# A change to a kernel

A Trainium2 kernel in Tile for eight cores. Each change is traced through the code before it is run; then its result is given, and at the end why.

## The inputs

From the reference program:

~~~python
kernel_name = 'mk_seq_postln_d1_jaxref_r8_254fb9'
_drawn_inputs = setup_float32
def setup_float32(seed: int=0):
    np.random.seed(seed)
    _w = jnp.asarray
    def _L0_attn_setup():
        import jax, jax.numpy as jnp
        import numpy as np
        NUM_HEADS = 16
        HIDDEN = 128
        HEAD = HIDDEN // NUM_HEADS
        key = jax.random.key(0)
        k1, k2 = jax.random.split(key)
        embeddings = jax.random.normal(k1, (4, 256, HIDDEN), dtype=jnp.float32)
        w_qkv = jax.random.normal(k2, (HIDDEN, 3 * HIDDEN), dtype=jnp.float32) * (1.0 / np.sqrt(HIDDEN))
        return {'embeddings': embeddings, 'w_qkv': w_qkv}
    _L0_attn_in = _L0_attn_setup()
    def _L0_ffn_setup():
        import jax, jax.numpy as jnp
        import numpy as np
        B, S, D = (2, 64, 128)
        E, K, I = (16, 8, 128)
        I_SH = 128
        ROUTE_SCALE = 2.826
        key = jax.random.key(0)
        ks = jax.random.split(key, 8)
        s = 0.02
        return {'x': jax.random.normal(ks[0], (B, S, D), dtype=jnp.float32), 'gate_w': jax.random.normal(ks[1], (E, D), dtype=jnp.float32) * s, 'expert_bias': jnp.zeros((E,), dtype=jnp.float32), 'w_gate': jax.random.normal(ks[2], (E, I, D), dtype=jnp.float32) * s, 'w_up': jax.random.normal(ks[3], (E, I, D), dtype=jnp.float32) * s, 'w_down': jax.random.normal(ks[4], (E, D, I), dtype=jnp.float32) * s, 'shared_gate_w': jax.random.normal(ks[5], (I_SH, D), dtype=jnp.float32) * s, 'shared_up_w': jax.random.normal(ks[6], (I_SH, D), dtype=jnp.float32) * s, 'shared_down_w': jax.random.normal(ks[7], (D, I_SH), dtype=jnp.float32) * s}
    _L0_ffn_in = _L0_ffn_setup()
    _d = {'L0_attn_embeddings': _L0_attn_in['embeddings'], 'L0_attn_w_qkv': _L0_attn_in['w_qkv'], 'L0_ffn_gate_w': _L0_ffn_in['gate_w'], 'L0_ffn_expert_bias': _L0_ffn_in['expert_bias'], 'L0_ffn_w_gate': _L0_ffn_in['w_gate'], 'L0_ffn_w_up': _L0_ffn_in['w_up'], 'L0_ffn_w_down': _L0_ffn_in['w_down'], 'L0_ffn_shared_gate_w': _L0_ffn_in['shared_gate_w'], 'L0_ffn_shared_up_w': _L0_ffn_in['shared_up_w'], 'L0_ffn_shared_down_w': _L0_ffn_in['shared_down_w']}
    _x0 = _d['L0_attn_embeddings']
    _d['L0_attn_embeddings'] = jax.random.normal(jax.random.fold_in(jax.random.key(0), 1), (8, 512, 128), dtype=_x0.dtype)
    del _x0
    return _d
def setup_float32(seed=0):
    import zlib
    import numpy as np
    out = dict(_drawn_inputs(seed))
    spreads = {'L0_ffn_expert_bias': (0.0, 0.8)}
    factors = {'L0_ffn_gate_w': 8.0,
     'L0_ffn_w_gate': 8.0,
     'L0_ffn_w_up': 8.0,
     'L0_ffn_w_down': 8.0,
     'L0_ffn_shared_gate_w': 8.0,
     'L0_ffn_shared_up_w': 8.0,
     'L0_ffn_shared_down_w': 8.0}
    for name, (base, spread) in spreads.items():
        noise = np.random.default_rng([zlib.crc32(name.encode()), seed]).standard_normal(out[name].shape)
        drawn = base * np.exp(spread * noise) if base else spread * noise
        out[name] = jnp.asarray(drawn.astype(out[name].dtype))
    for name, factor in factors.items():
        out[name] = (out[name] * factor).astype(out[name].dtype)
    return out
def setup_inputs():
    return {k: jnp.asarray(v).astype(jnp.bfloat16) for k, v in setup_float32(0).items()}
~~~

## The kernel

This version passes the check below.

~~~python
import numpy as np
import concourse.bass as bass
import concourse.tile as tile
from concourse import mybir
BF = mybir.dt.bfloat16
F32 = mybir.dt.float32
ALU = mybir.AluOpType
ACTF = mybir.ActivationFunctionType
ENG = mybir.EngineType
D = 128
NB = 4
H = 16
HD = 8
E = 16
NT = 32
SCALE = 1.0 / float(np.sqrt(128.0))
ROUTE_SCALE = 2.826
EPS = 1e-5
def input_shard_spec():
    return {"L0_attn_embeddings": (("core_a", "core_b", "hbm"), None, None)}
def kernel(tc, ins, outs):
    nc = tc.nc
    x_in = ins["L0_attn_embeddings"]
    out = outs[0]
    with (
        tc.sbuf_pool(name="const", bufs=1) as cp,
        tc.sbuf_pool(name="work", bufs=2) as wp,
        tc.sbuf_pool(name="pexp", bufs=4) as pp,
        tc.psum_pool(name="psS", bufs=2) as psS,
        tc.psum_pool(name="psC", bufs=2) as psC,
        tc.psum_pool(name="psM", bufs=2) as psM,
        tc.tile_pool(name="dram", bufs=1, space=bass.MemoryType.DRAM) as dp,
        tc.manual_schedule(),
    ):
        x_tok = cp.tile([128, NB, D], BF, name="x_tok")
        nc.sync.dma_start(out=x_tok[:], in_=x_in[0, :, :].rearrange("(p b) d -> p b d", b=NB))
        wqkv = cp.tile([128, 3 * D], BF, name="wqkv")
        nc.scalar.dma_start(out=wqkv[:], in_=ins["L0_attn_w_qkv"][:, :])
        nc.scalar.preload_act_table_set("exp_and_others")
        mask_np = np.zeros((128, H), np.float32)
        for p in range(128):
            mask_np[p, p // HD] = 1.0
        mask_t = nc.inline_tensor(mask_np, name="hmask")
        mask = cp.tile([128, H], F32, name="mask")
        nc.sync.dma_start(out=mask[:], in_=mask_t[:, :])
        wT = {nm: cp.tile([128, E + 1, 128], BF, name="wT" + nm) for nm in "ugd"}
        for nm, key, skey in (
            ("u", "L0_ffn_w_up", "L0_ffn_shared_up_w"),
            ("g", "L0_ffn_w_gate", "L0_ffn_shared_gate_w"),
            ("d", "L0_ffn_w_down", "L0_ffn_shared_down_w"),
        ):
            nc.sync.dma_start_transpose(out=wT[nm][:, 0:E, :].rearrange("p e i -> p (e i)"), in_=ins[key][:, :, :].rearrange("e i d -> (e i) d"))
            nc.sync.dma_start_transpose(out=wT[nm][:, E, :], in_=ins[skey][:, :])
        gw = cp.tile([16, D], BF, name="gw")
        nc.sync.dma_start(out=gw[:], in_=ins["L0_ffn_gate_w"][:, :])
        ebias16 = cp.tile([128, E], BF, name="ebias16")
        nc.sync.dma_start(out=ebias16[:], in_=ins["L0_ffn_expert_bias"][:].partition_broadcast(128))
        zt = cp.tile([128, 512], BF, name="zt")
        nc.vector.memset(zt[:], 0.0)
        idf = cp.tile([128, 128], F32, name="idf")
        idb = cp.tile([128, 128], BF, name="idb")
        mhalf = cp.tile([128, 1], F32, name="mhalf")
        nc.gpsimd.memset(idf[:], 1.0)
        nc.gpsimd.affine_select(
            out=idf[:], in_=idf[:], pattern=[[-1, 128]], compare_op=ALU.is_equal,
            fill=0.0, base=0, channel_multiplier=1,
        )
        nc.vector.tensor_copy(out=idb[:], in_=idf[:])
        nc.vector.memset(mhalf[:], -0.5)
        vaug = cp.tile([128, NB, H, HD + 1], BF, name="vaug")
        nc.vector.memset(vaug[:], 1.0)
        warm = psC.tile([128, 512], F32, tag="c", name="warm")
        for i in range(5):
            nc.tensor.matmul(warm[:], lhsT=zt[:, 0:128], rhs=zt[:], start=True, stop=True)
        xt_ps = psM.tile([128, 512], BF, tag="m", name="xt_ps")
        for b in range(NB):
            nc.tensor.transpose(xt_ps[:, b * 128:(b + 1) * 128], x_tok[:, b, :], idb[:])
        xT = cp.tile([128, 512], BF, name="xT")
        nc.vector.tensor_copy(out=xT[:], in_=xt_ps[:])
        q_ps = psM.tile([128, 512], F32, tag="m", name="q_ps")
        nc.tensor.matmul(q_ps[:, 0:128], lhsT=wqkv[:, 0:D], rhs=xT[:, 0:128], start=True, stop=True)
        k_ps = psC.tile([128, 512], F32, tag="c", name="k_ps")
        nc.tensor.matmul(k_ps[:], lhsT=wqkv[:, D:2 * D], rhs=xT[:], start=True, stop=True)
        q2_ps = psS.tile([128, 512], F32, tag="S", name="q2_ps")
        nc.tensor.matmul(q2_ps[:, 128:512], lhsT=wqkv[:, 0:D], rhs=xT[:, 128:512], start=True, stop=True)
        v_ps = psM.tile([128, NB, D], F32, tag="m", name="v_ps")
        for b in range(NB):
            nc.tensor.matmul(v_ps[:, b, :], lhsT=xT[:, b * 128:(b + 1) * 128], rhs=wqkv[:, 2 * D:3 * D], start=True, stop=True)
        kT = cp.tile([128, 512], BF, name="kT")
        qT = cp.tile([128, 512], BF, name="qT")
        kTm = [cp.tile([128, 512], BF, name=f"kTm{h}") for h in range(H)]
        nc.vector.tensor_copy(out=qT[:, 0:128], in_=q_ps[:, 0:128])
        nc.vector.tensor_scalar_mul(kTm[0][:], k_ps[:], mask[:, 0:1])
        nc.scalar.activation(kTm[1][:], k_ps[:], ACTF.Copy, scale=mask[:, 1:2])
        nc.scalar.activation(kT[:], k_ps[:], ACTF.Copy)
        POOLH = (7, 9, 11, 12, 13, 14, 15)
        def kmask(h):
            eng = nc.gpsimd if h in POOLH else nc.vector
            eng.tensor_scalar(kTm[h][:], kT[:], mask[:, h:h + 1], None, ALU.mult)
        for h in range(2, H):
            if h not in (8, 10):
                kmask(h)
        gwT = cp.tile([128, 16], F32, name="gwT")
        ebias = cp.tile([128, E], F32, name="ebias")
        x1 = [cp.tile([128, D], F32, name=f"x1_{b}") for b in range(NB)]
        x1T = [cp.tile([128, 128], BF, name=f"x1T{b}") for b in range(NB)]
        uc = [cp.tile([128, E + 1, 128], BF, name=f"uc{b}") for b in range(NB)]
        us = {b: cp.tile([128, E, 128], BF, name=f"us{b}") for b in (1, 2)}
        cb = [cp.tile([128, E, 128], BF, name=f"cb{b}") for b in range(NB)]
        SENDS = ((0, 1), (2,), (3,))
        mine = [cp.tile([128, len(g) * D], BF, name=f"mine{k}") for k, g in enumerate(SENDS)]
        every = [cp.tile([128, 8, len(g) * D], BF, name=f"every{k}") for k, g in enumerate(SENDS)]
        cdram = dp.tile([NB, E, 128], BF, name="cdram")
        wt_cur = {}
        def wt_tr(nm, e0, n, first, last, base, tot):
            if first:
                wt_cur["ps"] = psM.tile([128, tot, 128], BF, tag="m", name="wt_ps")
            ps = wt_cur["ps"]
            for i in range(n):
                nc.tensor.transpose(ps[:, e0 - base + i, :], raw[nm][:, e0 + i, :], idb[:])
            if last:
                nc.vector.tensor_copy(out=wT[nm][:, base:base + tot, :], in_=ps[:])
        S_tiles, P_tiles, ctxs = {}, {}, {}
        def emit_S(n):
            b, t = divmod(n, 8)
            S = psS.tile([128, 2, NB, 128], F32, tag="S", name="S")
            S_tiles[n] = S
            for ii in range(2):
                for kb in range(NB):
                    nc.tensor.matmul(
                        S[:, ii, kb, :], lhsT=kTm[2 * t + ii][:, kb * 128:(kb + 1) * 128],
                        rhs=qT[:, b * 128:(b + 1) * 128], start=True, stop=True,
                    )
        def emit_exp(n):
            P = pp.tile([128, 2, NB, 128], BF, tag="P", name="P")
            P_tiles[n] = P
            nc.scalar.activation(P[:], S_tiles[n][:], ACTF.Exp, scale=SCALE)
        def emit_ctx(n):
            b, t = divmod(n, 8)
            if t == 0:
                ctxs[b] = psC.tile([128, H, HD + 1], F32, tag="c", name="ctx")
            P = P_tiles.pop(n)
            for ii in range(2):
                for kb in range(NB):
                    nc.tensor.matmul(
                        ctxs[b][:, 2 * t + ii, :], lhsT=P[:, ii, kb, :], rhs=vaug[:, kb, 2 * t + ii, :],
                        start=(t == 0 and ii == 0 and kb == 0),
                        stop=(t == 7 and ii == 1 and kb == NB - 1),
                        skip_group_check=True,
                    )
        st_ = {}
        def rstd_of(mv):
            ve = wp.tile([128, 1], F32, tag="ve", name="ve")
            nc.gpsimd.tensor_scalar(ve[:], mv[:, 1:2], EPS, None, ALU.add)
            r = wp.tile([128, 1], F32, tag="r", name="rstd")
            nc.gpsimd.tensor_tensor(r[:], ve[:], mhalf[:], ALU.pow)
            return r
        def ln1_a(b):
            ctx = ctxs[b]
            rec = wp.tile([128, H], F32, tag="rec", name="rec")
            nc.vector.reciprocal(rec[:], ctx[:, :, HD])
            at = wp.tile([128, H, HD], F32, tag="at", name="at")
            nc.vector.tensor_tensor(at[:], ctx[:, :, 0:HD], rec[:].unsqueeze(2).broadcast_to([128, H, HD]), ALU.mult)
            y = wp.tile([128, D], F32, tag="y", name="y")
            nc.vector.tensor_tensor(y[:], at[:].rearrange("p h d -> p (h d)"), x_tok[:, b, :], ALU.add)
            st = wp.tile([128, 6], F32, tag="st", name="st")
            nc.vector.bn_stats(st[:], y[:])
            mv = wp.tile([128, 2], F32, tag="mv", name="mv")
            nc.vector.bn_aggr(mv[:], st[:])
            r = rstd_of(mv)
            st_[b] = dict(y=y, mv=mv, r=r)
        def ln1_b(b):
            s = st_[b]
            eng = nc.vector if b == 3 else nc.gpsimd
            eng.tensor_scalar(x1[b][:], s["y"][:], s["mv"][:, 0:1], s["r"][:], ALU.subtract, ALU.mult)
        def ln1_c(b):
            xp = psM.tile([128, 128], F32, tag="m", name="xp")
            nc.tensor.transpose(xp[:], x1[b][:], idf[:])
            x1Tf = wp.tile([128, 128], F32, tag="x1Tf", name="x1Tf")
            nc.vector.tensor_copy(out=x1Tf[:], in_=xp[:])
            if b == 3:
                nc.vector.tensor_copy(out=x1T[b][:], in_=xp[:])
            else:
                nc.gpsimd.tensor_copy(out=x1T[b][:], in_=x1Tf[:])
            st_[b]["x1Tf"] = x1Tf
        def gate_a(b):
            gp = psM.tile([128, E], F32, tag="m", name="gp")
            nc.tensor.matmul(gp[:], lhsT=st_[b]["x1Tf"][:], rhs=gwT[:], start=True, stop=True)
            st_[b]["gp"] = gp
        def gate_b(b, silu):
            gp = st_[b]["gp"]
            s = wp.tile([128, E], F32, tag="s", name="s")
            ex = wp.tile([128, E], F32, tag="ex", name="ex")
            e1 = wp.tile([128, E], F32, tag="e1", name="e1")
            if not silu:
                nc.scalar.activation(ex[:], gp[:], ACTF.Exp, scale=-1.0)
                nc.vector.tensor_scalar_add(e1[:], ex[:], 1.0)
                nc.vector.reciprocal(s[:], e1[:])
            else:
                nc.vector.tensor_scalar_add(e1[:], gp[:], 1e-12)
                nc.scalar.activation(ex[:], e1[:], ACTF.Silu)
                rg = wp.tile([128, E], F32, tag="rg", name="rg")
                nc.vector.reciprocal(rg[:], e1[:])
                nc.vector.tensor_tensor(s[:], ex[:], rg[:], ALU.mult)
            sel = wp.tile([128, E], F32, tag="sel", name="sel")
            nc.vector.tensor_tensor(sel[:], s[:], ebias[:], ALU.add)
            m8 = wp.tile([128, 8], F32, tag="m8", name="m8")
            nc.vector.max(m8[:], sel[:])
            rep = wp.tile([128, E], F32, tag="rep", name="rep")
            nc.vector.match_replace(rep[:], m8[:], sel[:], -3.0e38)
            w = wp.tile([128, E], F32, tag="w", name="w")
            sw = wp.tile([128, 1], F32, tag="sw", name="sw")
            nc.vector.scalar_tensor_tensor(w[:], rep[:], -2.9e38, s[:], ALU.is_lt, ALU.mult, accum_out=sw[:])
            rs = wp.tile([128, 1], F32, tag="rs", name="rs")
            nc.vector.reciprocal(rs[:], sw[:])
            c = wp.tile([128, E], BF, tag="c", name="c")
            nc.vector.tensor_scalar(c[:], w[:], rs[:], ROUTE_SCALE, ALU.mult, ALU.mult)
            st_[b]["c"] = c
        def gate_c(b):
            ct = psM.tile([16, 128], BF, tag="m", name="ct")
            nc.tensor.transpose(ct[:], st_[b]["c"][:], idb[:])
            cT = wp.tile([16, 128], BF, tag="cT", name="cT")
            nc.vector.tensor_copy(out=cT[:], in_=ct[:])
            nc.sync.dma_start(out=cdram[b, :, :], in_=cT[:])
            nc.sync.dma_start(
                out=cb[b][:], in_=cdram[b, :, :].rearrange("e t -> (e t)").partition_broadcast(128)
            )
        def up_mm(b, e0):
            n = 4 if e0 < E else 1
            ps = psM.tile([128, n, 128], F32, tag="m", name="u_ps")
            for i in range(n):
                nc.tensor.matmul(ps[:, i, :], lhsT=wT["u"][:, e0 + i, :], rhs=x1T[b][:], start=True, stop=True)
            return ps
        def up(b, e0):
            ps = up_mm(b, e0)
            if e0 == E:
                nc.vector.tensor_copy(out=uc[b][:, E:E + 1, :], in_=ps[:])
            elif b in us:
                nc.vector.tensor_copy(out=us[b][:, e0:e0 + 4, :], in_=ps[:])
            else:
                nc.vector.tensor_tensor(uc[b][:, e0:e0 + 4, :], ps[:], cb[b][:, e0:e0 + 4, :], ALU.mult)
        def ucmul(b, e0, n, eng):
            eng.tensor_tensor(uc[b][:, e0:e0 + n, :], us[b][:, e0:e0 + n, :], cb[b][:, e0:e0 + n, :], ALU.mult)
        def gwt():
            gw_ps = psM.tile([128, 16], BF, tag="m", name="gw_ps")
            nc.tensor.transpose(gw_ps[:], gw[:], idb[0:16, 0:16])
            nc.vector.tensor_copy(out=gwT[:], in_=gw_ps[:])
            nc.vector.tensor_copy(out=ebias[:], in_=ebias16[:])
        fill = {n: [] for n in range(NT + 1)}
        fill[0].append(lambda: (kmask(8), nc.vector.tensor_copy(out=qT[:, 128:512], in_=q2_ps[:, 128:512])))
        fill[1].append(lambda: kmask(10))
        fill[8].insert(0, gwt)
        def at_step(n, f):
            fill[min(n, NT)].append(f)
        for b in range(3):
            n0 = 8 * (b + 1)
            at_step(n0, lambda b=b: (ln1_a(b), ln1_b(b)))
            at_step(n0 + 3, lambda b=b: ln1_c(b))
            at_step(n0 + 4, lambda b=b: gate_a(b))
            at_step(n0 + 5, lambda b=b: gate_b(b, False))
            if b < 2:
                at_step(n0 + 8, lambda b=b: gate_c(b))
        for k, e0 in enumerate((0, 4, 8, 12, 16)):
            at_step((20, 21, 22, 23, 24)[k], lambda e0=e0: up(1, e0))
            at_step((25, 26, 27, 28, 29)[k], lambda e0=e0: up(0, e0))
        at_step(30, lambda: up(2, 0))
        at_step(31, lambda: (up(2, 4), ucmul(1, 0, 4, nc.gpsimd), ucmul(1, 4, 4, nc.gpsimd)))
        FF = []
        for b in range(NB):
            FF += [(b, 0, 8), (b, 8, 8), (b, 16, 1)]
        g_t, sg_t, h_t, y_t = {}, {}, {}, {}
        def emit_g(m):
            b, e0, n = FF[m]
            if n == 8:
                g = psS.tile([128, n, 128], F32, tag="S", name="g")
            else:
                g = psM.tile([128, n, 128], F32, tag="m", name="g1")
            for i in range(n):
                nc.tensor.matmul(g[:, i, :], lhsT=wT["g"][:, e0 + i, :], rhs=x1T[b][:], start=True, stop=True)
            g_t[m] = g
        def emit_silu(m):
            b, e0, n = FF[m]
            sg = wp.tile([128, n, 128], BF, tag=f"sg{n}", name="sg", bufs=3)
            nc.scalar.activation(sg[:], g_t[m][:], ACTF.Silu)
            sg_t[m] = sg
        def emit_h(m):
            b, e0, n = FF[m]
            h = wp.tile([128, n, 128], BF, tag=f"h{n}", name="h")
            nc.vector.tensor_tensor(h[:], sg_t[m][:], uc[b][:, e0:e0 + n, :], ALU.mult)
            h_t[m] = h
        def emit_d(m):
            b, e0, n = FF[m]
            if e0 == 0:
                y_t[b] = psC.tile([128, D], F32, tag="c", name="yp")
            for i in range(n):
                e = e0 + i
                nc.tensor.matmul(y_t[b][:], lhsT=h_t[m][:, i, :], rhs=wT["d"][:, e, :], start=(e == 0), stop=False)
            if n == 1:
                nc.tensor.matmul(y_t[b][:], lhsT=idf[:], rhs=x1[b][:], start=False, stop=True)
        def ln2(b):
            z = y_t[b]
            st = wp.tile([128, 6], F32, tag="st", name="st2")
            nc.vector.bn_stats(st[:], z[:])
            mv = wp.tile([128, 2], F32, tag="mv", name="mv2")
            nc.vector.bn_aggr(mv[:], st[:])
            st_[b] = dict(mv=mv, r=rstd_of(mv))
        def ln2_b(b):
            mv, r = st_[b]["mv"], st_[b]["r"]
            k = [i for i, g in enumerate(SENDS) if b in g][0]
            j = SENDS[k].index(b)
            nc.vector.tensor_scalar(mine[k][:, j * D:(j + 1) * D], y_t[b][:], mv[:, 0:1], r[:], ALU.subtract, ALU.mult)
        cb3 = {}
        def gate_c3():
            pass
        def h3(e0):
            m = 9 if e0 < 8 else 10
            ps = up_mm(3, e0)
            o = e0 % 8
            hp = wp.tile([128, 4, 128], BF, tag="hp", name="hp")
            nc.vector.tensor_tensor(hp[:], sg_t[m][:, o:o + 4, :], ps[:], ALU.mult)
            cbp = psM.tile([128, 4, 128], BF, tag="m", name="cbp")
            for i in range(4):
                c = st_[3]["c"]
                nc.tensor.transpose(cbp[:, i, :], c[:, e0 + i:e0 + i + 1].broadcast_to([128, 128]), idb[:])
            if o == 0:
                h_t[m] = wp.tile([128, 8, 128], BF, tag="h8", name="h")
            nc.vector.tensor_tensor(h_t[m][:, o:o + 4, :], hp[:], cbp[:], ALU.mult)
            if e0 == 0:
                y_t[3] = psC.tile([128, D], F32, tag="c", name="yp")
            for i in range(4):
                e = e0 + i
                nc.tensor.matmul(y_t[3][:], lhsT=h_t[m][:, o + i, :], rhs=wT["d"][:, e, :], start=(e == 0), stop=False)
        emit_S(0)
        for n in range(NT):
            emit_exp(n)
            if n == 0:
                nc.vector.tensor_copy(
                    out=vaug[:, :, :, 0:HD], in_=v_ps[:].rearrange("p b (h d) -> p b h d", h=H)
                )
            if n + 1 < NT:
                emit_S(n + 1)
            else:
                emit_g(0)
            if n >= 1:
                emit_ctx(n - 1)
            for f in fill[n]:
                f()
        emit_ctx(NT - 1)
        ln1_a(3)
        emit_silu(0)
        emit_g(1)
        up(2, 8)
        up(2, 12)
        ln1_b(3)
        ln1_c(3)
        gate_c(2)
        emit_silu(1)
        emit_g(2)
        gate_a(3)
        emit_silu(2)
        emit_h(0)
        gate_b(3, True)
        emit_d(0)
        emit_g(3)
        emit_g(4)
        emit_silu(3)
        up(2, 16)
        ucmul(1, 8, 4, nc.gpsimd)
        ucmul(1, 12, 4, nc.gpsimd)
        gate_c3()
        emit_h(1)
        emit_d(1)
        emit_silu(4)
        emit_h(2)
        emit_g(5)
        emit_d(2)
        emit_silu(5)
        emit_h(3)
        emit_g(6)
        emit_d(3)
        ln2(0)
        emit_silu(6)
        emit_h(4)
        emit_g(7)
        emit_d(4)
        emit_h(5)
        emit_d(5)
        ln2_b(0)
        emit_silu(7)
        emit_g(8)
        emit_silu(8)
        emit_g(9)
        emit_silu(9)
        ln2(1)
        ucmul(2, 0, 8, nc.vector)
        emit_h(6)
        emit_d(6)
        ln2_b(1)
        ucmul(2, 8, 8, nc.vector)
        emit_h(7)
        emit_d(7)
        emit_g(10)
        emit_silu(10)
        emit_h(8)
        emit_d(8)
        up(3, 16)
        emit_g(11)
        emit_silu(11)
        h3(0)
        h3(4)
        ln2(2)
        h3(8)
        h3(12)
        ln2_b(2)
        emit_h(11)
        emit_d(11)
        ln2(3)
        ln2_b(3)
        with tc.collective(replica_groups=[list(range(8))], shared_outs=[e[:] for e in every], sems=3) as cc:
            for k, g in enumerate(SENDS):
                recv = cc.sems[k]
                inc = cc.remote_dma_broadcast_einops(every[k][:], mine[k][:], remote_sem=recv, repeat="R p f -> S p R f")
                cc.wait_inc(recv, inc, acquire=[every[k][:]])
        ov = out.rearrange("r (p b) d -> p r b d", b=NB)
        for k, g in enumerate(SENDS):
            for half in range(2):
                eng = nc.sync if half == 0 else nc.scalar
                rs = slice(4 * half, 4 * half + 4)
                eng.dma_start(
                    out=ov[:, rs, g[0]:g[0] + len(g), :],
                    in_=every[k][:, rs, :].rearrange("p r (b d) -> p r b d", d=D),
                )
~~~

## The check

Each version is built for the chip and then run in the instruction-level simulator with its race detector on. The run must end, and the outputs must be finite and agree with the reference within bounds. A version can fail by a data race, a semaphore race, a deadlock, NaN or inf, wrong values, a read of memory that it has not written, or a refusal by the build. The simulator fills memory that was never written with NaN and refuses most reads of bytes that still belong to an earlier tile. Tile gives a tile its slot at its first write; tiles of one tag take their slots in the order in which the code first writes them, while other ready work may be reordered; a deadlock over slots is found when the kernel is built.

## Change 1, to the kernel above

~~~diff
--- before.py
+++ after.py
@@ -6,7 +6,6 @@
 F32 = mybir.dt.float32
 ALU = mybir.AluOpType
 ACTF = mybir.ActivationFunctionType
-ENG = mybir.EngineType
 D = 128
 NB = 4
 H = 16
@@ -16,6 +15,7 @@
 SCALE = 1.0 / float(np.sqrt(128.0))
 ROUTE_SCALE = 2.826
 EPS = 1e-5
+SENDS = ((0, 1), (2,), (3,))
 def input_shard_spec():
     return {"L0_attn_embeddings": (("core_a", "core_b", "hbm"), None, None)}
 def kernel(tc, ins, outs):
@@ -32,30 +32,36 @@
         tc.tile_pool(name="dram", bufs=1, space=bass.MemoryType.DRAM) as dp,
         tc.manual_schedule(),
     ):
-        x_tok = cp.tile([128, NB, D], BF, name="x_tok")
-        nc.sync.dma_start(out=x_tok[:], in_=x_in[0, :, :].rearrange("(p b) d -> p b d", b=NB))
+        xT = cp.tile([128, 512], BF, name="xT")
+        nc.sync.dma_start_transpose(out=xT[:], in_=x_in[0, :, :])
         wqkv = cp.tile([128, 3 * D], BF, name="wqkv")
         nc.scalar.dma_start(out=wqkv[:], in_=ins["L0_attn_w_qkv"][:, :])
-        nc.scalar.preload_act_table_set("exp_and_others")
         mask_np = np.zeros((128, H), np.float32)
         for p in range(128):
             mask_np[p, p // HD] = 1.0
         mask_t = nc.inline_tensor(mask_np, name="hmask")
         mask = cp.tile([128, H], F32, name="mask")
-        nc.sync.dma_start(out=mask[:], in_=mask_t[:, :])
+        nc.scalar.dma_start(out=mask[:], in_=mask_t[:, :])
+        nc.scalar.preload_act_table_set("exp_and_others")
+        x_tok = cp.tile([128, NB, D], BF, name="x_tok")
+        gw = cp.tile([16, D], BF, name="gw")
+        ebias16 = cp.tile([128, E], BF, name="ebias16")
         wT = {nm: cp.tile([128, E + 1, 128], BF, name="wT" + nm) for nm in "ugd"}
         for nm, key, skey in (
             ("u", "L0_ffn_w_up", "L0_ffn_shared_up_w"),
             ("g", "L0_ffn_w_gate", "L0_ffn_shared_gate_w"),
             ("d", "L0_ffn_w_down", "L0_ffn_shared_down_w"),
         ):
-            nc.sync.dma_start_transpose(out=wT[nm][:, 0:E, :].rearrange("p e i -> p (e i)"), in_=ins[key][:, :, :].rearrange("e i d -> (e i) d"))
+            nc.sync.dma_start_transpose(
+                out=wT[nm][:, 0:E, :].rearrange("p e i -> p (e i)"),
+                in_=ins[key][:, :, :].rearrange("e i d -> (e i) d"),
+            )
             nc.sync.dma_start_transpose(out=wT[nm][:, E, :], in_=ins[skey][:, :])
-        gw = cp.tile([16, D], BF, name="gw")
-        nc.sync.dma_start(out=gw[:], in_=ins["L0_ffn_gate_w"][:, :])
-        ebias16 = cp.tile([128, E], BF, name="ebias16")
-        nc.sync.dma_start(out=ebias16[:], in_=ins["L0_ffn_expert_bias"][:].partition_broadcast(128))
-        zt = cp.tile([128, 512], BF, name="zt")
+            if nm == "u":
+                nc.sync.dma_start(out=x_tok[:], in_=x_in[0, :, :].rearrange("(b p) d -> p b d", p=128))
+                nc.sync.dma_start(out=gw[:], in_=ins["L0_ffn_gate_w"][:, :])
+                nc.sync.dma_start(out=ebias16[:], in_=ins["L0_ffn_expert_bias"][:].partition_broadcast(128))
+        zt = cp.tile([128, 128], BF, name="zt")
         nc.vector.memset(zt[:], 0.0)
         idf = cp.tile([128, 128], F32, name="idf")
         idb = cp.tile([128, 128], BF, name="idb")
@@ -69,19 +75,16 @@
         nc.vector.memset(mhalf[:], -0.5)
         vaug = cp.tile([128, NB, H, HD + 1], BF, name="vaug")
         nc.vector.memset(vaug[:], 1.0)
-        warm = psC.tile([128, 512], F32, tag="c", name="warm")
-        for i in range(5):
-            nc.tensor.matmul(warm[:], lhsT=zt[:, 0:128], rhs=zt[:], start=True, stop=True)
-        xt_ps = psM.tile([128, 512], BF, tag="m", name="xt_ps")
-        for b in range(NB):
-            nc.tensor.transpose(xt_ps[:, b * 128:(b + 1) * 128], x_tok[:, b, :], idb[:])
-        xT = cp.tile([128, 512], BF, name="xT")
-        nc.vector.tensor_copy(out=xT[:], in_=xt_ps[:])
-        q_ps = psM.tile([128, 512], F32, tag="m", name="q_ps")
+        warm = psM.tile([128, 128], F32, tag="m", name="warm")
+        def warmup(n):
+            for i in range(n):
+                nc.tensor.matmul(warm[:], lhsT=zt[:], rhs=zt[:], start=True, stop=True)
+        warmup(20)
+        q_ps = psC.tile([128, 512], F32, tag="c", name="q_ps")
         nc.tensor.matmul(q_ps[:, 0:128], lhsT=wqkv[:, 0:D], rhs=xT[:, 0:128], start=True, stop=True)
-        k_ps = psC.tile([128, 512], F32, tag="c", name="k_ps")
+        k_ps = psS.tile([128, 512], F32, tag="S", name="k_ps")
         nc.tensor.matmul(k_ps[:], lhsT=wqkv[:, D:2 * D], rhs=xT[:], start=True, stop=True)
-        q2_ps = psS.tile([128, 512], F32, tag="S", name="q2_ps")
+        q2_ps = psC.tile([128, 512], F32, tag="c", name="q2_ps")
         nc.tensor.matmul(q2_ps[:, 128:512], lhsT=wqkv[:, 0:D], rhs=xT[:, 128:512], start=True, stop=True)
         v_ps = psM.tile([128, NB, D], F32, tag="m", name="v_ps")
         for b in range(NB):
@@ -93,35 +96,21 @@
         nc.vector.tensor_scalar_mul(kTm[0][:], k_ps[:], mask[:, 0:1])
         nc.scalar.activation(kTm[1][:], k_ps[:], ACTF.Copy, scale=mask[:, 1:2])
         nc.scalar.activation(kT[:], k_ps[:], ACTF.Copy)
-        POOLH = (7, 9, 11, 12, 13, 14, 15)
         def kmask(h):
-            eng = nc.gpsimd if h in POOLH else nc.vector
+            eng = nc.gpsimd if h >= 13 else nc.vector
             eng.tensor_scalar(kTm[h][:], kT[:], mask[:, h:h + 1], None, ALU.mult)
-        for h in range(2, H):
-            if h not in (8, 10):
-                kmask(h)
         gwT = cp.tile([128, 16], F32, name="gwT")
         ebias = cp.tile([128, E], F32, name="ebias")
         x1 = [cp.tile([128, D], F32, name=f"x1_{b}") for b in range(NB)]
-        x1T = [cp.tile([128, 128], BF, name=f"x1T{b}") for b in range(NB)]
-        uc = [cp.tile([128, E + 1, 128], BF, name=f"uc{b}") for b in range(NB)]
+        x1T = cp.tile([128, 512], BF, name="x1T")
+        uc = [cp.tile([128, E, 128], BF, name=f"uc{b}") for b in range(3)]
         us = {b: cp.tile([128, E, 128], BF, name=f"us{b}") for b in (1, 2)}
-        cb = [cp.tile([128, E, 128], BF, name=f"cb{b}") for b in range(NB)]
-        SENDS = ((0, 1), (2,), (3,))
+        cb = [cp.tile([128, E, 128], BF, name=f"cb{b}") for b in range(2)]
         mine = [cp.tile([128, len(g) * D], BF, name=f"mine{k}") for k, g in enumerate(SENDS)]
         every = [cp.tile([128, 8, len(g) * D], BF, name=f"every{k}") for k, g in enumerate(SENDS)]
-        cdram = dp.tile([NB, E, 128], BF, name="cdram")
-        wt_cur = {}
-        def wt_tr(nm, e0, n, first, last, base, tot):
-            if first:
-                wt_cur["ps"] = psM.tile([128, tot, 128], BF, tag="m", name="wt_ps")
-            ps = wt_cur["ps"]
-            for i in range(n):
-                nc.tensor.transpose(ps[:, e0 - base + i, :], raw[nm][:, e0 + i, :], idb[:])
-            if last:
-                nc.vector.tensor_copy(out=wT[nm][:, base:base + tot, :], in_=ps[:])
+        cdram = dp.tile([2, E, 128], BF, name="cdram")
         S_tiles, P_tiles, ctxs = {}, {}, {}
-        def emit_S(n):
+        def emit_S(n, gap=0):
             b, t = divmod(n, 8)
             S = psS.tile([128, 2, NB, 128], F32, tag="S", name="S")
             S_tiles[n] = S
@@ -131,6 +120,8 @@
                         S[:, ii, kb, :], lhsT=kTm[2 * t + ii][:, kb * 128:(kb + 1) * 128],
                         rhs=qT[:, b * 128:(b + 1) * 128], start=True, stop=True,
                     )
+                if ii == 0:
+                    warmup(gap)
         def emit_exp(n):
             P = pp.tile([128, 2, NB, 128], BF, tag="P", name="P")
             P_tiles[n] = P
@@ -171,17 +162,13 @@
             st_[b] = dict(y=y, mv=mv, r=r)
         def ln1_b(b):
             s = st_[b]
-            eng = nc.vector if b == 3 else nc.gpsimd
-            eng.tensor_scalar(x1[b][:], s["y"][:], s["mv"][:, 0:1], s["r"][:], ALU.subtract, ALU.mult)
+            nc.vector.tensor_scalar(x1[b][:], s["y"][:], s["mv"][:, 0:1], s["r"][:], ALU.subtract, ALU.mult)
         def ln1_c(b):
             xp = psM.tile([128, 128], F32, tag="m", name="xp")
             nc.tensor.transpose(xp[:], x1[b][:], idf[:])
             x1Tf = wp.tile([128, 128], F32, tag="x1Tf", name="x1Tf")
+            nc.vector.tensor_copy(out=x1T[:, b * 128:(b + 1) * 128], in_=xp[:])
             nc.vector.tensor_copy(out=x1Tf[:], in_=xp[:])
-            if b == 3:
-                nc.vector.tensor_copy(out=x1T[b][:], in_=xp[:])
-            else:
-                nc.gpsimd.tensor_copy(out=x1T[b][:], in_=x1Tf[:])
             st_[b]["x1Tf"] = x1Tf
         def gate_a(b):
             gp = psM.tile([128, E], F32, tag="m", name="gp")
@@ -216,7 +203,7 @@
             c = wp.tile([128, E], BF, tag="c", name="c")
             nc.vector.tensor_scalar(c[:], w[:], rs[:], ROUTE_SCALE, ALU.mult, ALU.mult)
             st_[b]["c"] = c
-        def gate_c(b):
+        def gate_dma(b):
             ct = psM.tile([16, 128], BF, tag="m", name="ct")
             nc.tensor.transpose(ct[:], st_[b]["c"][:], idb[:])
             cT = wp.tile([16, 128], BF, tag="cT", name="cT")
@@ -225,33 +212,43 @@
             nc.sync.dma_start(
                 out=cb[b][:], in_=cdram[b, :, :].rearrange("e t -> (e t)").partition_broadcast(128)
             )
-        def up_mm(b, e0):
-            n = 4 if e0 < E else 1
-            ps = psM.tile([128, n, 128], F32, tag="m", name="u_ps")
+        def gate_pe(b, half):
+            cbp = psM.tile([128, 8, 128], BF, tag="m", name="cbp")
+            c = st_[b]["c"]
+            for i in range(8):
+                e = 8 * half + i
+                nc.tensor.transpose(cbp[:, i, :], c[:, e:e + 1].broadcast_to([128, 128]), idb[:])
+            return cbp
+        def up_mm(b, e0, n, pool, tag):
+            ps = pool.tile([128, n, 128], F32, tag=tag, name="u_ps")
             for i in range(n):
-                nc.tensor.matmul(ps[:, i, :], lhsT=wT["u"][:, e0 + i, :], rhs=x1T[b][:], start=True, stop=True)
+                nc.tensor.matmul(
+                    ps[:, i, :], lhsT=wT["u"][:, e0 + i, :], rhs=x1T[:, b * 128:(b + 1) * 128], start=True, stop=True
+                )
             return ps
         def up(b, e0):
-            ps = up_mm(b, e0)
-            if e0 == E:
-                nc.vector.tensor_copy(out=uc[b][:, E:E + 1, :], in_=ps[:])
-            elif b in us:
+            ps = up_mm(b, e0, 4, psM, "m")
+            if b in us:
                 nc.vector.tensor_copy(out=us[b][:, e0:e0 + 4, :], in_=ps[:])
             else:
                 nc.vector.tensor_tensor(uc[b][:, e0:e0 + 4, :], ps[:], cb[b][:, e0:e0 + 4, :], ALU.mult)
         def ucmul(b, e0, n, eng):
             eng.tensor_tensor(uc[b][:, e0:e0 + n, :], us[b][:, e0:e0 + n, :], cb[b][:, e0:e0 + n, :], ALU.mult)
+        uss = cp.tile([128, 384], BF, name="uss")
+        def up_s():
+            ps = psM.tile([128, 384], F32, tag="m", name="us_ps")
+            nc.tensor.matmul(ps[:], lhsT=wT["u"][:, E, :], rhs=x1T[:, 0:384], start=True, stop=True)
+            nc.vector.tensor_copy(out=uss[:], in_=ps[:])
         def gwt():
             gw_ps = psM.tile([128, 16], BF, tag="m", name="gw_ps")
             nc.tensor.transpose(gw_ps[:], gw[:], idb[0:16, 0:16])
             nc.vector.tensor_copy(out=gwT[:], in_=gw_ps[:])
             nc.vector.tensor_copy(out=ebias[:], in_=ebias16[:])
         fill = {n: [] for n in range(NT + 1)}
-        fill[0].append(lambda: (kmask(8), nc.vector.tensor_copy(out=qT[:, 128:512], in_=q2_ps[:, 128:512])))
-        fill[1].append(lambda: kmask(10))
-        fill[8].insert(0, gwt)
+        fill[0].append(lambda: nc.vector.tensor_copy(out=qT[:, 128:512], in_=q2_ps[:, 128:512]))
+        fill[6].append(gwt)
         def at_step(n, f):
-            fill[min(n, NT)].append(f)
+            fill[n].append(f)
         for b in range(3):
             n0 = 8 * (b + 1)
             at_step(n0, lambda b=b: (ln1_a(b), ln1_b(b)))
@@ -259,86 +256,77 @@
             at_step(n0 + 4, lambda b=b: gate_a(b))
             at_step(n0 + 5, lambda b=b: gate_b(b, False))
             if b < 2:
-                at_step(n0 + 8, lambda b=b: gate_c(b))
-        for k, e0 in enumerate((0, 4, 8, 12, 16)):
-            at_step((20, 21, 22, 23, 24)[k], lambda e0=e0: up(1, e0))
-            at_step((25, 26, 27, 28, 29)[k], lambda e0=e0: up(0, e0))
-        at_step(30, lambda: up(2, 0))
-        at_step(31, lambda: (up(2, 4), ucmul(1, 0, 4, nc.gpsimd), ucmul(1, 4, 4, nc.gpsimd)))
-        FF = []
-        for b in range(NB):
-            FF += [(b, 0, 8), (b, 8, 8), (b, 16, 1)]
+                at_step(n0 + 8, lambda b=b: gate_dma(b))
+        for k, e0 in enumerate((0, 4, 8, 12)):
+            at_step((20, 21, 22, 23)[k], lambda e0=e0: up(1, e0))
+            at_step((23, 24, 25, 26)[k], lambda e0=e0: up(0, e0))
+            at_step((28, 29, 30, 30)[k], lambda e0=e0: up(2, e0))
+        at_step(31, up_s)
+        at_step(31, lambda: ucmul(1, 0, 8, nc.gpsimd))
+        FF = [(b, e0) for b in range(NB) for e0 in (0, 8)]
         g_t, sg_t, h_t, y_t = {}, {}, {}, {}
         def emit_g(m):
-            b, e0, n = FF[m]
-            if n == 8:
-                g = psS.tile([128, n, 128], F32, tag="S", name="g")
-            else:
-                g = psM.tile([128, n, 128], F32, tag="m", name="g1")
-            for i in range(n):
-                nc.tensor.matmul(g[:, i, :], lhsT=wT["g"][:, e0 + i, :], rhs=x1T[b][:], start=True, stop=True)
+            b, e0 = FF[m]
+            g = psS.tile([128, 8, 128], F32, tag="S", name="g")
+            for i in range(8):
+                nc.tensor.matmul(g[:, i, :], lhsT=wT["g"][:, e0 + i, :], rhs=x1T[:, b * 128:(b + 1) * 128], start=True, stop=True)
             g_t[m] = g
         def emit_silu(m):
-            b, e0, n = FF[m]
-            sg = wp.tile([128, n, 128], BF, tag=f"sg{n}", name="sg", bufs=3)
+            sg = wp.tile([128, 8, 128], BF, tag="sg8", name="sg", bufs=4)
             nc.scalar.activation(sg[:], g_t[m][:], ACTF.Silu)
             sg_t[m] = sg
-        def emit_h(m):
-            b, e0, n = FF[m]
-            h = wp.tile([128, n, 128], BF, tag=f"h{n}", name="h")
-            nc.vector.tensor_tensor(h[:], sg_t[m][:], uc[b][:, e0:e0 + n, :], ALU.mult)
+        def emit_h(m, eng):
+            b, e0 = FF[m]
+            h = wp.tile([128, 8, 128], BF, tag="h8", name="h", bufs=4)
+            eng.tensor_tensor(h[:], sg_t[m][:], uc[b][:, e0:e0 + 8, :], ALU.mult)
             h_t[m] = h
         def emit_d(m):
-            b, e0, n = FF[m]
+            b, e0 = FF[m]
             if e0 == 0:
                 y_t[b] = psC.tile([128, D], F32, tag="c", name="yp")
-            for i in range(n):
-                e = e0 + i
-                nc.tensor.matmul(y_t[b][:], lhsT=h_t[m][:, i, :], rhs=wT["d"][:, e, :], start=(e == 0), stop=False)
-            if n == 1:
-                nc.tensor.matmul(y_t[b][:], lhsT=idf[:], rhs=x1[b][:], start=False, stop=True)
+                nc.tensor.matmul(y_t[b][:], lhsT=idf[:], rhs=x1[b][:], start=True, stop=False)
+            for i in range(8):
+                nc.tensor.matmul(y_t[b][:], lhsT=h_t[m][:, i, :], rhs=wT["d"][:, e0 + i, :], start=False, stop=(m == 7 and i == 7))
+        hs = cp.tile([128, 512], BF, name="hs")
+        def emit_ds(b, stop=True):
+            nc.tensor.matmul(y_t[b][:], lhsT=hs[:, b * 128:(b + 1) * 128], rhs=wT["d"][:, E, :], start=False, stop=stop)
+        def gs_mm(lo, hi):
+            ps = psM.tile([128, hi - lo], F32, tag="m", name="gs_ps")
+            nc.tensor.matmul(ps[:], lhsT=wT["g"][:, E, :], rhs=x1T[:, lo:hi], start=True, stop=True)
+            return ps
         def ln2(b):
             z = y_t[b]
             st = wp.tile([128, 6], F32, tag="st", name="st2")
             nc.vector.bn_stats(st[:], z[:])
             mv = wp.tile([128, 2], F32, tag="mv", name="mv2")
             nc.vector.bn_aggr(mv[:], st[:])
-            st_[b] = dict(mv=mv, r=rstd_of(mv))
+            r = rstd_of(mv)
+            st_[b] = dict(mv=mv, r=r)
+            if b < 3:
+                nmr = wp.tile([128, 1], F32, tag="nmr", name="nmr")
+                nc.gpsimd.tensor_scalar(nmr[:], mv[:, 0:1], r[:], -1.0, ALU.mult, ALU.mult)
+                st_[b]["nmr"] = nmr
         def ln2_b(b):
-            mv, r = st_[b]["mv"], st_[b]["r"]
             k = [i for i, g in enumerate(SENDS) if b in g][0]
             j = SENDS[k].index(b)
-            nc.vector.tensor_scalar(mine[k][:, j * D:(j + 1) * D], y_t[b][:], mv[:, 0:1], r[:], ALU.subtract, ALU.mult)
-        cb3 = {}
-        def gate_c3():
-            pass
-        def h3(e0):
-            m = 9 if e0 < 8 else 10
-            ps = up_mm(3, e0)
-            o = e0 % 8
-            hp = wp.tile([128, 4, 128], BF, tag="hp", name="hp")
-            nc.vector.tensor_tensor(hp[:], sg_t[m][:, o:o + 4, :], ps[:], ALU.mult)
-            cbp = psM.tile([128, 4, 128], BF, tag="m", name="cbp")
-            for i in range(4):
-                c = st_[3]["c"]
-                nc.tensor.transpose(cbp[:, i, :], c[:, e0 + i:e0 + i + 1].broadcast_to([128, 128]), idb[:])
-            if o == 0:
-                h_t[m] = wp.tile([128, 8, 128], BF, tag="h8", name="h")
-            nc.vector.tensor_tensor(h_t[m][:, o:o + 4, :], hp[:], cbp[:], ALU.mult)
-            if e0 == 0:
-                y_t[3] = psC.tile([128, D], F32, tag="c", name="yp")
-            for i in range(4):
-                e = e0 + i
-                nc.tensor.matmul(y_t[3][:], lhsT=h_t[m][:, o + i, :], rhs=wT["d"][:, e, :], start=(e == 0), stop=False)
-        emit_S(0)
+            dst = mine[k][:, j * D:(j + 1) * D]
+            if b < 3:
+                nc.scalar.activation(dst, y_t[b][:], ACTF.Identity, bias=st_[b]["nmr"][:], scale=st_[b]["r"][:])
+            else:
+                nc.vector.tensor_scalar(dst, y_t[b][:], st_[b]["mv"][:, 0:1], st_[b]["r"][:], ALU.subtract, ALU.mult)
+        emit_S(0, gap=4)
         for n in range(NT):
             emit_exp(n)
             if n == 0:
+                for h in range(2, 6):
+                    kmask(h)
                 nc.vector.tensor_copy(
                     out=vaug[:, :, :, 0:HD], in_=v_ps[:].rearrange("p b (h d) -> p b h d", h=H)
                 )
+                for h in range(6, H):
+                    kmask(h)
             if n + 1 < NT:
-                emit_S(n + 1)
+                emit_S(n + 1, gap=4 if n == 0 else 0)
             else:
                 emit_g(0)
             if n >= 1:
@@ -347,86 +335,81 @@
                 f()
         emit_ctx(NT - 1)
         ln1_a(3)
+        cbp = [gate_pe(2, 0), gate_pe(2, 1)]
+        for k in range(2):
+            nc.vector.tensor_tensor(uc[2][:, 8 * k:8 * k + 8, :], us[2][:, 8 * k:8 * k + 8, :], cbp[k][:], ALU.mult)
         emit_silu(0)
         emit_g(1)
-        up(2, 8)
-        up(2, 12)
+        emit_silu(1)
         ln1_b(3)
+        gs = gs_mm(0, 384)
+        emit_g(2)
         ln1_c(3)
-        gate_c(2)
-        emit_silu(1)
-        emit_g(2)
+        sgs = cp.tile([128, 512], BF, name="sgs")
+        nc.scalar.activation(sgs[:, 0:384], gs[:], ACTF.Silu)
+        emit_silu(2)
         gate_a(3)
-        emit_silu(2)
-        emit_h(0)
+        emit_g(3)
+        emit_h(0, nc.gpsimd)
+        emit_h(1, nc.vector)
         gate_b(3, True)
+        emit_silu(3)
+        ucmul(1, 8, 8, nc.gpsimd)
+        nc.vector.tensor_tensor(hs[:, 0:384], sgs[:, 0:384], uss[:], ALU.mult)
         emit_d(0)
-        emit_g(3)
+        emit_d(1)
+        emit_ds(0)
         emit_g(4)
-        emit_silu(3)
-        up(2, 16)
-        ucmul(1, 8, 4, nc.gpsimd)
-        ucmul(1, 12, 4, nc.gpsimd)
-        gate_c3()
-        emit_h(1)
-        emit_d(1)
         emit_silu(4)
-        emit_h(2)
+        s3 = psM.tile([128, 2, 128], F32, tag="m", name="s3")
+        nc.tensor.matmul(s3[:, 0, :], lhsT=wT["g"][:, E, :], rhs=x1T[:, 384:512], start=True, stop=True)
+        nc.tensor.matmul(s3[:, 1, :], lhsT=wT["u"][:, E, :], rhs=x1T[:, 384:512], start=True, stop=True)
+        nc.scalar.activation(sgs[:, 384:512], s3[:, 0, :], ACTF.Silu)
+        emit_h(2, nc.vector)
+        nc.vector.tensor_tensor(hs[:, 384:512], sgs[:, 384:512], s3[:, 1, :], ALU.mult)
+        emit_h(3, nc.vector)
+        cbp = [gate_pe(3, 0), gate_pe(3, 1)]
         emit_g(5)
+        emit_silu(5)
         emit_d(2)
-        emit_silu(5)
-        emit_h(3)
+        emit_d(3)
+        emit_ds(1)
+        ln2(0)
         emit_g(6)
-        emit_d(3)
-        ln2(0)
         emit_silu(6)
-        emit_h(4)
+        emit_h(4, nc.vector)
+        emit_h(5, nc.vector)
+        ln2(1)
         emit_g(7)
+        emit_silu(7)
         emit_d(4)
-        emit_h(5)
         emit_d(5)
+        emit_ds(2)
         ln2_b(0)
-        emit_silu(7)
-        emit_g(8)
-        emit_silu(8)
-        emit_g(9)
-        emit_silu(9)
-        ln2(1)
-        ucmul(2, 0, 8, nc.vector)
-        emit_h(6)
-        emit_d(6)
         ln2_b(1)
-        ucmul(2, 8, 8, nc.vector)
-        emit_h(7)
-        emit_d(7)
-        emit_g(10)
-        emit_silu(10)
-        emit_h(8)
-        emit_d(8)
-        up(3, 16)
-        emit_g(11)
-        emit_silu(11)
-        h3(0)
-        h3(4)
+        u3 = [up_mm(3, 0, 8, psS, "S")]
+        u3.append(up_mm(3, 8, 8, psS, "S"))
         ln2(2)
-        h3(8)
-        h3(12)
+        for k in range(2):
+            hp = wp.tile([128, 8, 128], BF, tag="hp", name="hp")
+            nc.vector.tensor_tensor(hp[:], sg_t[6 + k][:], u3[k][:], ALU.mult)
+            h = wp.tile([128, 8, 128], BF, tag="h8", name="h", bufs=4)
+            nc.vector.tensor_tensor(h[:], hp[:], cbp[k][:], ALU.mult)
+            h_t[6 + k] = h
+            emit_d(6 + k)
+            if k == 0:
+                emit_ds(3, stop=False)
         ln2_b(2)
-        emit_h(11)
-        emit_d(11)
         ln2(3)
         ln2_b(3)
         with tc.collective(replica_groups=[list(range(8))], shared_outs=[e[:] for e in every], sems=3) as cc:
             for k, g in enumerate(SENDS):
-                recv = cc.sems[k]
-                inc = cc.remote_dma_broadcast_einops(every[k][:], mine[k][:], remote_sem=recv, repeat="R p f -> S p R f")
-                cc.wait_inc(recv, inc, acquire=[every[k][:]])
-        ov = out.rearrange("r (p b) d -> p r b d", b=NB)
+                inc = cc.remote_dma_broadcast_einops(every[k][:], mine[k][:], remote_sem=cc.sems[k], repeat="R p f -> S p R f")
+                cc.wait_inc(cc.sems[k], inc, acquire=[every[k][:]])
+        ov = out.rearrange("r (b p) d -> p r b d", p=128)
         for k, g in enumerate(SENDS):
             for half in range(2):
                 eng = nc.sync if half == 0 else nc.scalar
                 rs = slice(4 * half, 4 * half + 4)
-                eng.dma_start(
-                    out=ov[:, rs, g[0]:g[0] + len(g), :],
-                    in_=every[k][:, rs, :].rearrange("p r (b d) -> p r b d", d=D),
-                )
+                for j, b in enumerate(g):
+                    eng.dma_start(out=ov[:, rs, b, :], in_=every[k][:, rs, j * D:(j + 1) * D])
~~~

### Trace

1. Diff in order.
- Head: `ENG` goes; `SENDS` moves to module level.
- Loads: `xT` now comes by DMA transpose; `x_tok` is re-laid as `(b p)`; `mask` moves to the scalar queue; `x_tok`, `gw`, `ebias16` load after the "u" weights; `zt` shrinks to 128 columns.
- PSUM start: `warm` goes to psM, `q_ps` and `q2_ps` to psC, `k_ps` to psS; `xt_ps` goes away.
- Masks: `kmask(2..15)` runs inside trip 0. `x1T` becomes one tile; `uc` has 3 tiles, `cb` and `cdram` 2.
- New helpers: `gate_dma`, `gate_pe`, `up_mm` with a pool, `up_s`, `gs_mm`, `emit_ds`, `nmr`, `uss`, `hs`, `sgs`. FF has 8 entries.
- Tail re-ordered; output view `(b p)`.

2. Token order. `xT` column j is token j, and block b covers tokens 128b to 128b+127. `x_tok` with `"(b p) d -> p b d"` puts token 128b+p at [p, b]. The output uses `"r (b p) d -> p r b d"`. All three agree. The sliced output shapes are [128, 4, 128] on both sides. The transpose writes SBUF from a 2-byte [512, 128] source, with 512 a multiple of 16. All DMA transposes issue from sync, so they are one stream, and the crossbar corruption in the Trainium skill's DMA page arises only between two streams.

3. PSUM size. psS is 2 × 4 KiB (4 banks), psC 2 banks, psM 2 banks: 8 in all. The bf16 `cbp` [128, 8, 128] is 2048 bytes, one bank. `us_ps` and `gs_ps` at 384 fp32 are 1536 bytes. `u3` takes the 4 KiB "S" slots, and each 128-column matmul stays in one bank.

4. Opening slots. psM: `warm` slot 0, `v_ps` slot 1. The last `warm` write is in `emit_S(1, gap=4)`. The next psM tile is `gw_ps` at step 6, so it follows on the same PE queue. psC: `q_ps` slot 0, `q2_ps` slot 1; ctx0 at trip 1 needs `q_ps`, freed by the `qT[:, 0:128]` copy; ctx1 needs `q2_ps`, freed in `fill[0]`. psS: `k_ps` slot 0, S(0) slot 1, S(1) slot 0 after the three reads of `k_ps`. All those reads are written earlier.

5. Are masked keys written before use? S(0) uses kTm[0] and kTm[1], from `k_ps`. S(1) uses 2 and 3; `kmask(2..15)` all precede `emit_S(1)` in trip 0. S(7) uses 14 and 15, from GpSimd with SBUF operands only. `qT[:, 128:512]` is written in trip 0 and first read by S(8). No unwritten read here.

6. Fill steps. Step 16 `gate_dma(0)`, step 24 `gate_dma(1)`, so `cdram[b]` and `cb[b]` see only b = 0, 1. up(1, ·) at 20 to 23, up(0, ·) at 23 to 26, up(2, ·) at 28, 29, 30, 30. Step 20: `gp(1)` then `u_ps`; in step 21 `gate_b(1)`, which reads `gp`, is written before up(1,4). Step 28: the same for b = 2, with `gate_b(2)` first at 29. `x1T[:, 256:384]` is written at 27, before its reads at 28 and in `up_s` at 31. The largest index is 31, inside `fill`.

7. psM in the tail. `up_s`, then two `cbp` tiles (b=2), both consumed by the `uc[2]` products; `gs` slot 0, `xp` slot 1; `gp(3)` and `s3` after the `sgs` activation and the `xp` copies free those; then two `cbp` tiles for b=3. These need `gp` read by `gate_b(3)` and `s3` read by the Silu and the `hs` product. Every reader is written earlier. Nothing else uses psM after that, so holding both to the end blocks nobody.

8. Work-pool slots. sg8 has 4 slots: sg4 to sg7 are covered by the releases of `emit_h(0)`, h(1), h(2) and h(3), all earlier. h8 has 4: h4 needs d(0), h5 d(1), h6 d(2), h7 d(3), all earlier. The `mv` and `r` of ln2(0) and ln2(1) live together in two slots; ln2(2) comes after both `ln2_b` calls. `nmr` likewise.

9. psC in the tail. ctx2 slot 0, ctx3 slot 1, y0 slot 0, y1 slot 1. `emit_d(4)` makes y2, which needs y0's slot. y0's last reader is `ln2_b(0)`, written after `emit_d(4)`, `emit_d(5)` and `emit_ds(2)`. Is this a cycle? `ln2_b(0)` is `nc.scalar.activation`. It needs `nmr` and `r` from ln2(0) and, ahead of it on ScalarE, `emit_silu(7)`. That needs g(7), which stands before d(4) on PE and needs the slot freed by silu(5). Nothing in this chain waits for d(4). PE stalls at the first y2 matmul until ScalarE has read y0, then goes on.

10. Could the builder still stop there? If it had to place every instruction in written order across engines, y2 would find no slot. By the stated rule other ready work may be reordered, and `ln2_b(0)` is ready on another engine. What `tc.manual_schedule()` restricts is not printed. With per-engine order kept there is no cycle; this remains the main risk. y3 at `emit_d(6)` needs y1, whose `ln2_b(1)` is written earlier.

11. Accumulation of y. `idf` × `x1[b]` has `start=True`; d matmuls have `start=False`; `emit_ds` stops for b = 0 to 2; for b = 3 `emit_ds(3, stop=False)` lies between d(6) and d(7), and m=7, i=7 stops. Terms: residual, 16 experts, shared expert. Each y has its own bank, so no other `first_mm` clears its bits, in the sense of the Trainium skill's PSUM page.

12. Values. uc[1] comes from `ucmul(1, 0, 8)` and `(1, 8, 8)`, before h(2) and h(3). uc[2] is both halves of us × cbp. `gate_pe` transposes a broadcast column, so every partition holds c[t, e]. Shared part: `sgs`·`uss` for 0:384, and `s3` for the rest. LN2: Identity(r·y − mean·r), with `nmr` as mean · r · −1, equals the subtract form. `st_[2]["c"]` and `st_[3]["c"]` are read before ln2 replaces the dictionaries.

13. Operand legality. The products with `cbp`, `s3` and `u3` each have one PSUM input, on VectorE. The GpSimd h(0), `ucmul` and `nmr` touch SBUF only. The ScalarE and VectorE reads of `s3` share a bank, but the `hs` product needs `sgs` and so follows the Silu. No live name still refers to `ENG`, the old `gate_c` or `cb[2]`.

14. Collective: three semaphores, one per send, `wait_inc` with `acquire` on each `every[k]`, unchanged in substance. SBUF additions (`uss`, `hs`, `sgs`, deeper sg8 and h8) are largely offset by the dropped `uc`, `cb` and `xt` parts, so no space concern arises.

15. Weighing. No value, race or coverage fault was found. The riskiest new access is the first y2 write in `emit_d(4)`, closed by the ScalarE read in `ln2_b(0)`, which depends on nothing behind it on PE. A pass is forecast, with a slot deadlock at build as the leading alternative.

Verdict before the run: it passes the check (chance of passing: 72 in 100).

### Result

The version passed the check.

## Why change 1 passed

A near version deadlocked:

~~~text
concourse.bass_interp.DeadlockException: Deadlock detected!
Tile s3_1352 (needed by I-1353, InstMatmult from kernel.py::387) is waiting for a slot of tag 'm' of pool 'psM' (bufs=2); all of that tag's slots are held by cbp_1228, cbp_1237.
If the tiles on a line above must be live at the same time, raise bufs= for their tag or give some of them another tag.
Core 0, ins I-1354, InstMatmult from kernel.py::388 deadlocked waiting for instruction I-1353, InstMatmult from kernel.py::387 to start in instruction I-1354
Core 0, ins I-1355, InstActivation from kernel.py::389 deadlocked waiting for instruction I-1354, InstMatmult from kernel.py::388 to complete in instruction I-1355
[cut]
~~~

From that version to this one:

~~~diff
--- before.py
+++ after.py
@@ -287,5 +287,5 @@
                 nc.tensor.matmul(y_t[b][:], lhsT=idf[:], rhs=x1[b][:], start=True, stop=False)
             for i in range(8):
-                nc.tensor.matmul(y_t[b][:], lhsT=h_t[m][:, i, :], rhs=wT["d"][:, e0 + i, :], start=False, stop=False)
+                nc.tensor.matmul(y_t[b][:], lhsT=h_t[m][:, i, :], rhs=wT["d"][:, e0 + i, :], start=False, stop=(m == 7 and i == 7))
         hs = cp.tile([128, 512], BF, name="hs")
         def emit_ds(b, stop=True):
@@ -362,5 +362,10 @@
         emit_g(4)
         emit_silu(4)
+        s3 = psM.tile([128, 2, 128], F32, tag="m", name="s3")
+        nc.tensor.matmul(s3[:, 0, :], lhsT=wT["g"][:, E, :], rhs=x1T[:, 384:512], start=True, stop=True)
+        nc.tensor.matmul(s3[:, 1, :], lhsT=wT["u"][:, E, :], rhs=x1T[:, 384:512], start=True, stop=True)
+        nc.scalar.activation(sgs[:, 384:512], s3[:, 0, :], ACTF.Silu)
         emit_h(2, nc.vector)
+        nc.vector.tensor_tensor(hs[:, 384:512], sgs[:, 384:512], s3[:, 1, :], ALU.mult)
         emit_h(3, nc.vector)
         cbp = [gate_pe(3, 0), gate_pe(3, 1)]
@@ -384,8 +389,4 @@
         ln2_b(1)
         u3 = [up_mm(3, 0, 8, psS, "S")]
-        s3 = psM.tile([128, 2, 128], F32, tag="m", name="s3")
-        nc.tensor.matmul(s3[:, 0, :], lhsT=wT["g"][:, E, :], rhs=x1T[:, 384:512], start=True, stop=True)
-        nc.tensor.matmul(s3[:, 1, :], lhsT=wT["u"][:, E, :], rhs=x1T[:, 384:512], start=True, stop=True)
-        nc.scalar.activation(sgs[:, 384:512], s3[:, 0, :], ACTF.Silu)
         u3.append(up_mm(3, 8, 8, psS, "S"))
         ln2(2)
@@ -393,6 +394,4 @@
             hp = wp.tile([128, 8, 128], BF, tag="hp", name="hp")
             nc.vector.tensor_tensor(hp[:], sg_t[6 + k][:], u3[k][:], ALU.mult)
-            if k == 0:
-                nc.vector.tensor_tensor(hs[:, 384:512], sgs[:, 384:512], s3[:, 1, :], ALU.mult)
             h = wp.tile([128, 8, 128], BF, tag="h8", name="h", bufs=4)
             nc.vector.tensor_tensor(h[:], hp[:], cbp[k][:], ALU.mult)
~~~

The tight place is pool psM, with `bufs=2` under tag "m". After `gate_a(3)` the code writes `s3`, then the two tiles of `cbp = [gate_pe(3, 0), gate_pe(3, 1)]`. Those two are read only near the end, by `nc.vector.tensor_tensor(h[:], hp[:], cbp[k][:], ALU.mult)`, so any later "m" tile must wait for those products.

Here `s3` comes first. Both its readers, the Silu into `sgs[:, 384:512]` and `nc.vector.tensor_tensor(hs[:, 384:512], sgs[:, 384:512], s3[:, 1, :], ALU.mult)`, stand before `gate_pe(3, 0)`. The `hs` product frees the slot without needing any `cbp`, and no "m" tile follows.

The near version wrote `s3` between the two `u3` tiles, and its `hs` product ahead of the first `cbp` product on VectorE. The message says `s3_1352` waits for tag 'm', all held by `cbp_1228` and `cbp_1237`. From the code, `s3` needed the `cbp[0]` product to run, that product stood behind the `hs` product on an in-order engine, and the `hs` product needed `s3`. The message names the slot holders; the VectorE leg is read from the code.

The deciding rule, from the stated tile rules and the code: a slot's holder must be releasable without the tile waiting for it.

On a chip. No chip run of this version is shown, and a pass in the simulator leaves that open.

The trace in hindsight. The forecast was right. Step 7 decided it: it put `s3` before the last two `cbp` tiles, found every reader written earlier and saw that no later tile uses psM. Step 15 ranked y2 above this as the riskiest access.

Step 11, "Each y has its own bank", is false: psC has two banks, and y2 takes y0's slot, as step 9 says. The accumulation stays sound because the uses are successive.

Step 14, "dropped `uc`, `cb` and `xt` parts", is false for `xt`: `xt_ps` was a psM tile, so it frees no SBUF.

The pass settles step 10's doubt: y2, written ahead of `ln2_b(0)`, does not deadlock the build. Step 10 rested on unprinted behaviour of `tc.manual_schedule()`.

To carry over. When a tile is moved among others of a two-slot PSUM tag, list who holds both slots at its first write, and check that the instructions releasing one do not stand behind a reader of the new tile on an engine that `tc.manual_schedule()` keeps in written order.
